# A change to a kernel

A Trainium2 kernel in raw Bass. Each change is traced through the code before it is run; then its result is given, and at the end why.

## The inputs

From the reference program:

~~~python
kernel_name = 'mk_seq_postln_d1_jaxref_r4_c45933'
_drawn_inputs = setup_inputs
def setup_inputs(seed: int=0):
    np.random.seed(seed)
    _w = jnp.asarray
    def _L0_attn_setup():
        import jax, jax.numpy as jnp
        import numpy as np
        K_FACTOR = 0.5
        key = jax.random.key(seed)
        k1, k2, k3, k4 = jax.random.split(key, 4)
        B, S, H, I = (1, 512, 1024, 2752)
        x = jax.random.normal(k1, (B, S, H), dtype=jnp.float32)
        w_gate = jax.random.normal(k2, (I, H), dtype=jnp.float32) * 0.02
        w_up = jax.random.normal(k3, (I, H), dtype=jnp.float32) * 0.02
        w_down = jax.random.normal(k4, (H, I), dtype=jnp.float32) * 0.02
        return {'x': x, 'w_gate': w_gate, 'w_up': w_up, 'w_down': w_down}
    _L0_attn_in = _L0_attn_setup()
    def _L0_ffn_setup():
        import jax, jax.numpy as jnp
        import numpy as np
        LORA_SCALING = 1.0 / 2.0
        def _qlora_linear(x, wq, A, B):
            w = jnp.tile(wq, (1, 4))
            base = x @ w.T
            lora = x @ A.T @ B.T
            return base + lora * LORA_SCALING
        key = jax.random.key(seed)
        ks = jax.random.split(key, 10)
        d, h, r = (1024, 2752, 2)
        return {'x': jax.random.normal(ks[0], (16, 1, d), dtype=jnp.float32), 'w1q': jax.random.normal(ks[1], (h, d // 4), dtype=jnp.float32) * 0.02, 'a1': jax.random.normal(ks[2], (r, d), dtype=jnp.float32) * 0.02, 'b1': jax.random.normal(ks[3], (h, r), dtype=jnp.float32) * 0.02, 'w3q': jax.random.normal(ks[4], (h, d // 4), dtype=jnp.float32) * 0.02, 'a3': jax.random.normal(ks[5], (r, d), dtype=jnp.float32) * 0.02, 'b3': jax.random.normal(ks[6], (h, r), dtype=jnp.float32) * 0.02, 'w2q': jax.random.normal(ks[7], (d, h // 4), dtype=jnp.float32) * 0.02, 'a2': jax.random.normal(ks[8], (r, h), dtype=jnp.float32) * 0.02, 'b2': jax.random.normal(ks[9], (d, r), dtype=jnp.float32) * 0.02}
    _L0_ffn_in = _L0_ffn_setup()
    _d = {'L0_attn_x': _L0_attn_in['x'], 'L0_attn_w_gate': _L0_attn_in['w_gate'], 'L0_attn_w_up': _L0_attn_in['w_up'], 'L0_attn_w_down': _L0_attn_in['w_down'], 'L0_ffn_w1q': _L0_ffn_in['w1q'], 'L0_ffn_a1': _L0_ffn_in['a1'], 'L0_ffn_b1': _L0_ffn_in['b1'], 'L0_ffn_w3q': _L0_ffn_in['w3q'], 'L0_ffn_a3': _L0_ffn_in['a3'], 'L0_ffn_b3': _L0_ffn_in['b3'], 'L0_ffn_w2q': _L0_ffn_in['w2q'], 'L0_ffn_a2': _L0_ffn_in['a2'], 'L0_ffn_b2': _L0_ffn_in['b2']}
    _x0 = _d['L0_attn_x']
    _d['L0_attn_x'] = jax.random.normal(jax.random.fold_in(jax.random.key(seed), 1), (2, 1024, 1024), dtype=_x0.dtype)
    del _x0
    return _d
def setup_inputs(seed=0):
    import zlib
    import numpy as np
    out = dict(_drawn_inputs(seed))
    spreads = {}
    factors = {'L0_ffn_a1': 8.0,
     'L0_ffn_b1': 8.0,
     'L0_ffn_a3': 8.0,
     'L0_ffn_b3': 8.0,
     'L0_ffn_a2': 8.0,
     'L0_ffn_b2': 8.0}
    for name, (base, spread) in spreads.items():
        noise = np.random.default_rng([zlib.crc32(name.encode()), seed]).standard_normal(out[name].shape)
        drawn = base * np.exp(spread * noise) if base else spread * noise
        out[name] = jnp.asarray(drawn.astype(out[name].dtype))
    for name, factor in factors.items():
        out[name] = (out[name] * factor).astype(out[name].dtype)
    return out
~~~

## The kernel

This version passes the check below. Parts that the changes do not touch are left out, as marked.

~~~python
from contextlib import ExitStack
import concourse.bass as bass
from concourse import mybir
F32 = mybir.dt.float32
F32R = mybir.dt.float32r
I8 = mybir.dt.int8
I32 = mybir.dt.int32
ALU = mybir.AluOpType
ACT = mybir.ActivationFunctionType
AX = mybir.AxisListType
P = 128
TOK, H, I = 2048, 1024, 2752
TB = 512
NB = TOK // TB
NT = TB // P
KH = H // P
CW = 512
WIDTHS = (CW, CW, CW, CW, 384, 320)
NJ = len(WIDTHS)
FIRST = [sum(WIDTHS[:j]) for j in range(NJ)]
assert sum(WIDTHS) == I
EW = 344
KEEP_FROM = I // 2
NC = -(-I // P)
TAIL = I - (NC - 1) * P
SQ = 32
GROUPS = P // SQ
RING = 5
SETS = [list(range(FIRST[j] // P, -(-(FIRST[j] + WIDTHS[j]) // P))) for j in range(NJ)]
ROUNDS = 6
BIG = 1.0e30
EPS = 1e-5
NG = NJ * KH
ND = 2 * NC
Y_ROWS = NT * H // TB
YC = NC - Y_ROWS
J_Y = next(j for j in range(NJ) if SETS[j][-1] >= YC)
J_ORDER = list(range(J_Y, NJ)) + list(range(J_Y - 1, -1, -1))
D_ORDER = [c for j in J_ORDER for c in SETS[j][::-1]]
Y_USED = 2 * (NC - SETS[J_Y][0])
assert TAIL == P // 2 and sorted(D_ORDER) == list(range(NC))
J_LAST = [J_Y - 1] + [j for j in J_ORDER if j != J_Y - 1]
D_LAST = [c for j in J_LAST for c in SETS[j][::-1]]
Y_USED_LAST = Y_USED + 2 * len(SETS[J_Y - 1])
XF_BANKS = ((4, 6, 5), (2, 3, 7), (5, 6, 7))
FOLDED = [(0, 0), (0, 1), (1, 0), (1, 1), (0, 2), (1, 2), (2, 0), (2, 1), (2, 2)]
Q4 = 4
HQ = H // Q4
KQ = HQ // P
IQ = I // Q4
CQ = -(-IQ // P)
LASTQ = IQ - (CQ - 1) * P
PAIR = 2 * LASTQ
R = 2
LORA = 0.5
STEPS = (CQ - 1) * Q4 + Q4 // 2
IB = (CQ - 1) * Q4 * P + Q4 // 2 * PAIR
T2 = PAIR
LR = T2 + R
assert T2 % 32 == 0 and LR <= P
NW2 = 2 * CQ
UP = 32
QUAD = (0, UP, 2 * UP, 3 * UP)
LX = QUAD[-1] + 3 * R
PAIRS = STEPS // 2
FOLDS = 2 * CQ
SENT_0 = (16, 20, 24, 32, 36, 43)
CAST_0 = (21, 25, 29, 37, 41, 47)
A_AT, A_LAST = (8, 11, 12, 13), (6, 8, 10, 12)
TOKENS_AT, TOKENS_LAST = (14, 15, 21, 24), (13, 14, 21, 25)
STORE_AT, STORE_LAST = (19, 22, 30, 31), (19, 23, 28, 32)
def sent_at(b, n):
    first = SENT_0 if b == 0 else [KH * (j + 2) - 1 for j in range(NJ)]
    at = [(j, n - f) for j, f in enumerate(first)]
    twos = {2: (0, 1), 3: (2, 3)}
    ones = {2: (0,), 3: (1,), 4: (2,), 5: (3,)}
    return [(j, k, (twos if b == 0 or j == NJ - 1 else ones).get(k, ())) for j, k in at if 0 <= k < GROUPS + 2]
def cast_at(b, n):
    first = CAST_0 if b == 0 else [KH * (j + 2) + (6 if j < NJ - 1 else 4) for j in range(NJ)]
    return [(j, n - f) for j, f in enumerate(first) if f <= n < f + NT]
def width(j):
    return WIDTHS[j]
def d_order(b):
    return D_ORDER if b < NB - 1 else D_LAST
def gate_at(b):
    return 0 if b == 0 else 2 * NG + (2 * NG + ND) * (b - 1)
def up_at(b):
    return NG if b == 0 else gate_at(b) + NG + ND
def down_at(b):
    return gate_at(b + 1) + (NG if b < NB - 1 else 0)
LAST_D = down_at(NB - 1)
USED2 = LAST_D + ND
def rows_of(c):
    return P if c < CQ - 1 else PAIR
def rows2_of(c):
    return P if c < CQ - 1 else LR
def steps_of(c):
    return Q4 if c < CQ - 1 else Q4 // 2
def number(h, p, bb):
    return 2 * PAIRS * h + 2 * p + bb
def ends(p):
    return p % 2 == 1 or p == PAIRS - 1
def place(m):
    c = m // Q4
    return c, m - Q4 * c, rows_of(c)
class Steps:
    def __init__(self, eng, sem):
        self.eng, self.sem, self.base, self.n, self.outer = eng, sem, 0, 0, []
    def mark(self, ins):
        ins.then_inc(self.sem, 1)
        self.n += 1
        return self
    def done(self):
        self.eng.wait_ge(self.sem, self.base + self.n)
    def done_apart(self, passed):
        self.done()
        self.eng.sem_inc(passed, 1)
    def loop(self, i, per):
        self.outer.append((self.base, self.n))
        self.base, self.n = self.base + self.n + i * per, 0
    def end(self, per, count):
        assert self.n == per, (self.n, per)
        base, n = self.outer.pop()
        self.base, self.n = base, n + per * count
def program(nc, xT, xtok, wg, wu, wd, w13, w2, a13, arow, a2, b1, b3, out):
    x1 = nc.dram_tensor("x1", (NB, P, NT, H), F32, kind="Internal").ap()
    folded = nc.dram_tensor("folded", (3, P, NT * HQ), F32, kind="Internal").ap()
    turning = nc.dram_tensor("turning", (NB, NJ, P, NT * CW), F32, kind="Internal").ap()
    with ExitStack() as ctx:
        def sem(name):
            return ctx.enter_context(nc.semaphore(name))
        room = 212600
        arena = ctx.enter_context(nc.sbuf_tensor("arena", [P, room], I8))
        start = nc.sbuf_base - room if nc.sbuf_base >= room else 0
        at = {"next": start}
        def sb(name, shape, dt, size, offset=None):
            n = size
            for d in shape[1:]:
                n *= d
            o = at["next"] if offset is None else offset
            if offset is None:
                at["next"] = -(-(o + n) // 32) * 32
                assert at["next"] <= start + room, (name, at["next"] - start)
            at[name] = o
            return nc.alloc_sbuf_tensor_at(name, shape, dt, offset=o)
        v = sb("v", [P, NT, I], F32, 4)
        hTh = sb("hTh", [P, NC * TB], F32R, 4)
        hTl = sb("hTl", [P, NC * TB], F32R, 4)
        squares = sb("squares", [P, NC * TB], F32, 4, offset=at["hTh"])
        landed = sb("landed", [P, NC * TB], F32, 4, offset=at["hTl"])
        s0 = sb("s0", [P, NT * I], F32, 4, offset=at["hTh"])
        w0 = sb("w0", [P, NT * I], F32, 4, offset=at["hTl"])
        xTh = sb("xTh", [P, KH, TB], F32R, 4)
        xTl = sb("xTl", [P, KH, TB], F32R, 4)
        wh = sb("wh", [P, RING * CW], F32R, 4)
        wl = sb("wl", [P, RING * CW], F32R, 4)
        x_in_place = sb("x_in_place", [P, KH, TB], F32, 4, offset=at["xTl"])
        w_in_place = sb("w_in_place", [P, RING * CW], F32, 4, offset=at["wl"])
        sgn = sb("sgn", [P, NT, I], I8, 1)
        junkd = sb("junkd", [P, I], I8, 1)
        junka = sb("junka", [P, I // 2], I8, 1)
        ident = sb("ident", [P, P], F32, 4)
        y = sb("y", [P, NT, H], F32, 4, offset=at["hTh"] + YC * TB * 4)
        scr = sb("scr", [P, I // 2], F32, 4)
        mags = sb("mags", [P, NT, NJ], F32, 4)
        tc = sb("tc", [P, 2, NT], F32, 4)
        lc = sb("lc", [P, 2, NT], F32, 4)
        hc = sb("hc", [P, 2, NT], F32, 4)
        le = sb("le", [P, 2, NT], F32, 4)
        qa = sb("qa", [P, 2, NT], F32, 4)
        qb = sb("qb", [P, 2, NT], F32, 4)
        negt = sb("negt", [P, NT], F32, 4)
        ssum = sb("ssum", [P, 2, 2], F32, 4)
        sadd = sb("sadd", [P, 2], F32, 4)
        cand = sb("cand", [P, 16], F32, 4)
        top8 = sb("top8", [P, 8], F32, 4)
        pick = sb("pick", [P, 8], F32, 4)
        iota8 = sb("iota8", [P, 8], F32, 4)
        flag = sb("flag", [P, 1], F32, 4)
        bit = sb("bit", [P, NT], I32, 4)
        taken = sb("taken", [P, NT], I32, 4)
        carry = sb("carry", [P, 1], F32, 4)
        stats = sb("stats", [P, NT, 2, 6], F32, 4)
        mv = sb("mv", [P, NT, 2], F32, 4)
        ve = sb("ve", [P, NT], F32, 4)
        mhalf = sb("mhalf", [P, NT], F32, 4)
        rstd = sb("rstd", [P, NT], F32, 4)
        nbias = sb("nbias", [P, NT], F32, 4)
        dots = sb("dots", [P, NB - 1, NT, 2, R], F32, 4)
        xt = (sb("xt0", [P, H], F32, 4, offset=at["scr"]), sb("xt1", [P, H], F32, 4, offset=at["junkd"]))
        assert at["junkd"] + 4 * H <= at["ident"]
        junkx = sb("junkx", [P, H], I8, 1, offset=at["scr"] + 4 * H)
        assert at["scr"] + 5 * H <= at["mags"]
        over = {"at": at["v"]}
        def put(name, shape, dt):
            n = 4
            for d in shape[1:]:
                n *= d
            o = over["at"]
            over["at"] = -(-(o + n) // 32) * 32
            return sb(name, shape, dt, 4, offset=o)
        w2h = put("w2h", [P, CQ, H], F32R)
        b13 = put("b13", [P, IB], F32R)
        a13s = put("a13s", [P, KH, LX], F32)
        a2raw = put("a2raw", [P, STEPS, R], F32)
        split_b = put("split_b", [P, 2], F32)
        split_x = put("split_x", [P, 2], F32)
        rep = put("rep", [P, 2, NT, P], F32)
        assert over["at"] <= at["hTh"]
        over["at"] = at["xTh"]
        w2l = put("w2l", [P, CQ, H], F32R)
        w2_in_place = sb("w2_in_place", [P, CQ, H], F32, 4, offset=at["w2l"])
        xa = put("xa", [P, 2, H], F32)
        assert over["at"] <= at["wh"]
        over["at"] = at["hTh"]
        xsh = put("xsh", [P, 2, KQ, TB], F32R)
        xsl = put("xsl", [P, 2, KQ, TB], F32R)
        lx = put("lx", [P, 2, TB], F32R)
        acc = put("acc", [P, 2, R, TB], F32)
        assert over["at"] <= at["y"]
        over["at"] = at["hTl"]
        hq0h = put("hq0h", [P, CQ, TB], F32R)
        hq0l = put("hq0l", [P, CQ, TB], F32R)
        hq1h = put("hq1h", [P, CQ, TB], F32R)
        w13l = put("w13l", [P, 2, 2, 512], F32R)
        assert over["at"] <= at["xTh"]
        over["at"] = at["wh"]
        hq1l = put("hq1l", [P, CQ, TB], F32R)
        w13h = put("w13h", [P, 2, 2, 512], F32R)
        assert over["at"] <= at["sgn"]
        hqh, hql = (hq0h, hq1h), (hq0l, hq1l)
        fold = (sb("fold0", [P, CQ, TB], F32, 4, offset=at["hq0l"]), sb("fold1", [P, CQ, TB], F32, 4, offset=at["hq1l"]))
        w13_in_place = sb("w13_in_place", [P, 2, 2, 512], F32, 4, offset=at["w13l"])
        ya = (sb("ya0", [P, 2, H], F32, 4, offset=at["w13l"]), sb("ya1", [P, 2, H], F32, 4, offset=at["w13h"]))
        over["at"] = at["sgn"]
        x1T = put("x1T", [P, 2, KH, P], F32)
        xf = put("xf", [P, KQ, P], F32)
        rep2 = put("rep2", [P, NT, P], F32)
        assert over["at"] <= at["ident"]
        over["at"] = at["sgn"]
        sg = put("sg", [P, 2, TB], F32)
        h2 = put("h2", [P, 2, TB], F32)
        over["at"] = at["sgn"]
        braw = put("braw", [P, IB], F32)
        assert over["at"] <= at["ident"]
        over["at"] = at["scr"]
        rest = put("rest", [P, TB], F32)
        sel = put("sel", [P, R, LR], F32)
        assert over["at"] <= at["mags"]
        halves = sb("halves", [P, KH // 2, P], F32, 4, offset=at["rest"])
        def down_done(name, h):
            c = (at[name] - at[h]) // (TB * 4)
            assert c <= YC
            return LAST_D + 2 * (NC - c)
        def y_tile(b, t):
            return ya[t // 2][:, t % 2, :] if b % 2 == 0 else y[:, t, :]
        psum = ctx.enter_context(nc.psum_tensor("banks", [P, 8, 512], F32))
        banks = [psum[:, i, :] for i in range(8)]
        raw_in = [sem(f"raw_in{i}") for i in range(RING)]
        w13_in = [[sem(f"w13_in{i}{w}") for w in range(2)] for i in range(2)]
        x_raw = [sem(f"x_raw{i}") for i in range(KH)]
        x_hi, x_lo = sem("x_hi"), sem("x_lo")
        w2_raw = [sem(f"w2_raw{i}") for i in range(NW2)]
        w2_hi, w2_lo = sem("w2_hi"), sem("w2_lo")
        hi_done, lo_done, pe_used = sem("hi_done"), sem("lo_done"), sem("pe_used")
        g_done, g_freed = sem("g_done"), sem("g_freed")
        u0_copied, w0_ready = sem("u0_copied"), sem("w0_ready")
        u_done, u_freed = sem("u_done"), sem("u_freed")
        squares_done, t_hi, t_lo = sem("squares_done"), sem("t_hi"), sem("t_lo")
        t_out = sem("t_out")
        t_in = [sem(f"t_in{i}") for i in range(2)]
# ... lines 272 to 285 left out
        a_in, tok_done, xf_out, xf_in = sem("a_in"), sem("tok_done"), sem("xf_out"), sem("xf_in")
# ... lines 287 to 297 left out
        FRONT, BACK = slice(0, NT - 1), slice(NT - 1, NT)
        def ring(n, cols=CW):
            return slice(n % RING * CW, n % RING * CW + cols)
        J_A = next(j for j in range(NJ) if FIRST[j] + width(j) > I - H)
        def in_chunk(j, t):
            o = NT * FIRST[j] + t * width(j)
            return slice(o, o + width(j))
        def cols(j):
            return slice(FIRST[j], FIRST[j] + width(j))
        def h_part(h, j, g):
            n = len(SETS[j]) * P
            o = SETS[j][0] * TB + g * n
            return h[:, o:o + n]
        def h_tile(h, c, g):
            j = next(j for j in range(NJ) if c in SETS[j])
            m = c - SETS[j][0]
            return h_part(h, j, g)[:, m * P:(m + 1) * P]
        @block.sync
        def _(sp):
            def load(n, src, cols):
                if n >= RING:
                    sp.wait_ge(pe_used, n - RING + 1)
                sp.sem_inc(passed_sp, 1)
                sp.dma_start(w_in_place[:, ring(n, cols)], src).then_inc(raw_in[n % RING], 16)
            def load_gu(w, base, i):
                load(base + i, w[i, :, 0:width(i // KH)], width(i // KH))
            def load_x(b, k):
                if b:
                    sp.wait_ge(pe_used, gate_at(b) - KH + k + 1)
                sp.sem_inc(passed_sp, 1)
                sp.dma_start(x_in_place[:, k, :], xT[b, :, k * TB:(k + 1) * TB]).then_inc(x_raw[k], 16)
# ... lines 329 to 343 left out
            def load_a_row(b, c):
                sp.wait_ge(squares_done, NT * NJ * b)
                sp.sem_inc(passed_sp, 1)
                sp.dma_start(v[:, c, I - H:I], arow[:, c, :]).then_inc(a_in, 16)
            def load_tokens(b, t):
                n = NT * b + t
                sp.wait_ge(x1_out, 16 * NT * (b + 1))
                if n >= 2:
                    sp.sem_inc(passed_sp, 1)
                    sp.wait_ge(xf_out, 16 * (n - 1))
                sp.sem_inc(passed_sp, 1)
                sp.dma_start(xt[n % 2][:, :], x1[b, :, t, :]).then_inc(xt_in[n % 2], 16)
            def store_folded(b, t):
                n = NT * b + t
                sp.wait_ge(tok_done, n + 1)
                sp.sem_inc(passed_sp, 1)
                sp.dma_start(folded[b, :, t * HQ:(t + 1) * HQ], xt[n % 2][:, 0:HQ]).then_inc(xf_out, 16)
            def tokens_at(b, i, a_at, store_at, load_at):
                if i in a_at:
                    load_a_row(b, a_at.index(i))
                if i in store_at:
                    store_folded(b - 2, store_at.index(i))
                if i in load_at:
                    load_tokens(b - 2, load_at.index(i))
            def load_gate(b):
                for i in range(NG):
                    load_gu(wg, gate_at(b), i)
                    if b >= 2:
                        tokens_at(b, i, A_AT, STORE_AT, TOKENS_AT)
                    if b == 1:
                        send_squares(0, i)
# ... lines 375 to 381 left out
            def load_up(b):
                for i in range(NG):
                    load_gu(wu, up_at(b), i)
                    if b:
                        send_squares(b, i)
                    if b < NB - 1 and i >= NG - 3:
                        load_x(b + 1, i - (NG - 3))
            def load_d(b, d):
                c, n = d_order(b)[d // 2], d % 2
                load(down_at(b) + d, wd[c * P:(c + 1) * P, n * 512:(n + 1) * 512], CW)
            def x_tiles(b):
                sp.wait_ge(pe_used, down_at(b) + (Y_USED if b < NB - 1 else Y_USED_LAST))
                sp.sem_inc(passed_sp, 1)
                sp.dma_start(y[:, :, :], xtok[b, :, :, :]).then_inc(x_in, 16)
# ... lines 396 to 404 left out
            def load_w2(d):
                rows = rows2_of(d // 2)
                sp.dma_start(w2_in_place[0:rows, d // 2, (d % 2) * 512:(d % 2 + 1) * 512],
                             w2[d // 2, 0:rows, (d % 2) * 512:(d % 2 + 1) * 512]).then_inc(w2_raw[d], 16)
            def load_small():
                sp.wait_ge(t_hi, NT * NJ * NB)
                sp.dma_start(a13s[:, :, :], a13).then_inc(small_in, 16)
                sp.dma_start(a2raw[:, :, :], a2).then_inc(small_in, 16)
            def load_b(g, half):
                sp.wait_ge(b_zero, 1)
                for i, src in ((0, b1), (1, b3)):
                    r0 = UP * (2 * half + i) + R * g
                    sp.dma_start(braw[r0:r0 + R, :], src).then_inc(b_in, 16)
            def load_xa(b, t):
                sp.wait_ge(x1_out, 16 * NT * (b + 1))
                sp.sem_inc(passed_sp, 1)
                if t < 2:
                    sp.wait_ge(xf_turned, (6, 9)[t])
                else:
                    sp.wait_ge(x1t_done, t - 1)
                sp.sem_inc(passed_sp, 1)
                sp.dma_start(xa[:, (t + 1) % 2, :], x1[b, :, t, :]).then_inc(xa_in[t % 2], 16)
            def load_xf(b):
                sp.wait_ge(xf_out, 16 * NT * (b + 1))
                sp.sem_inc(passed_sp, 1)
                if b == 2:
                    sp.wait_ge(xf_turned, 2)
                    sp.sem_inc(passed_sp, 1)
                sp.dma_start(xa[:, b % 2, :], folded[b, :, :]).then_inc(xf_in, 16)
            def load_13(h, p):
                n = PAIRS * h + p
                if n >= 2:
                    sp.wait_ge(w13_used, n - 1)
                else:
                    sp.wait_ge(pe_used, LAST_D + Y_USED_LAST)
                if h and p < 2:
                    sp.sem_inc(passed_sp, 1)
                    sp.wait_ge(out_done, 16 * NT * (2 * h - 1))
                for w in range(2):
                    sp.sem_inc(passed_sp, 1)
                    sp.dma_start(w13_in_place[:, n % 2, w, :], w13[p, w, :, :]).then_inc(w13_in[n % 2][w], 16)
# ... lines 446 to 458 left out
            for d in range(ND):
                load_d(NB - 1, d)
                send_squares(NB - 1, NG + d)
                tokens_at(NB, d, A_LAST, STORE_LAST, TOKENS_LAST)
                if d == 5:
                    sp.wait_ge(pe_used, LAST_D)
# ... lines 465 to 502 left out
            def less(hi, lo, landed, done):
                nc.gpsimd.tensor_tensor(lo, landed, hi.bitcast(F32), ALU.subtract).then_inc(done, 1)
            def low(n, hi, lo, landed):
                pool.wait_ge(hi_done, n + 1)
                less(hi, lo, landed, lo_done)
            def low_gu(base, i):
                s = ring(base + i, width(i // KH))
                low(base + i, wh[:, s], wl[:, s], w_in_place[:, s])
            def low_x(b, k):
                pool.wait_ge(x_hi, KH * b + k + 1)
                less(xTh[:, k, :], xTl[:, k, :], x_in_place[:, k, :], x_lo)
            def low_d(b, d):
                n = down_at(b) + d
                s = ring(n)
                if d_order(b)[d // 2] < NC - 1:
                    low(n, wh[:, s], wl[:, s], w_in_place[:, s])
                else:
                    pool.wait_ge(lo_done, n)
                    low(n, wh[TAIL:P, s], wh[TAIL:P, s], w_in_place[TAIL:P, s])
                    pool.wait_ge(lo_done, n + 1)
            def gate_times_up(j, t):
                w = w0[:, in_chunk(j, t)]
                pool.wait_ge(u0_copied, 4 * j + t + 1)
                nc.gpsimd.tensor_tensor(w, w, s0[:, in_chunk(j, t)], ALU.mult).then_inc(w0_ready, 1)
            def low_gate(b):
                for i in range(NG):
                    if b and i < KH:
                        low_x(b, i)
                    low_gu(gate_at(b), i)
                    if b == 1 and KH <= i < KH + NT:
                        gate_times_up(NJ - 1, i - KH)
            def inv_std(n, whole=slice(0, NT)):
                pool.wait_ge(ve_ready, n + 1)
                nc.gpsimd.tensor_tensor(rstd[:, whole], ve[:, whole], mhalf[:, whole], ALU.pow).then_inc(rstd_ready, 1)
# ... lines 537 to 557 left out
            def low_13(h, p):
                n = PAIRS * h + p
                for w in range(2):
                    pool.wait_ge(w13_hi, 2 * n + w + 1)
                    less(w13h[:, n % 2, w, :], w13l[:, n % 2, w, :], w13_in_place[:, n % 2, w, :], w13_lo)
            def low_q(h, c, bb):
                rows = rows_of(c)
                pool.wait_ge(qh_done, FOLDS * h + 2 * c + bb + 1)
                nc.gpsimd.tensor_tensor(hql[bb][0:rows, c, :], fold[bb][0:rows, c, :], hqh[bb][0:rows, c, :].bitcast(F32),
                                        ALU.subtract).then_inc(ql_done, 1)
            def pairs(h):
                for p in range(PAIRS):
                    if p < PAIRS - 1:
                        low_13(h, p + 1)
                    if p and ends(p - 1):
                        low_q(h, (p - 1) // 2, 1)
                    if ends(p):
                        low_q(h, p // 2, 0)
                low_q(h, CQ - 1, 1)
# ... lines 577 to 589 left out
            def high(landed, count, hi, piece):
                act.wait_ge(landed, count)
                nc.scalar.copy(hi, piece).then_inc(hi_done, 1)
            def high_ring(n, cols):
                high(raw_in[n % RING], 16 * (n // RING + 1), wh[:, ring(n, cols)], w_in_place[:, ring(n, cols)])
            def high_gu(base, i):
                high_ring(base + i, width(i // KH))
            def high_d(b, d):
                high_ring(down_at(b) + d, CW)
            def high_x(b, k):
                act.wait_ge(x_raw[k], 16 * b + 16)
                nc.scalar.copy(xTh[:, k, :], x_in_place[:, k, :]).then_inc(x_hi, 1)
            def evac(b, j):
                if b >= 2 and j == J_A:
                    act.wait_ge(tok_done, NT * (b - 1))
                for t in range(NT):
                    if t < NT - 1:
                        act.wait_ge(g_done, 3 * NJ * b + 3 * j + t + 1)
                    else:
                        act.wait_ge(pe_used, gate_at(b) + KH * (j + 1))
                    if b == 1:
                        act.wait_ge(u_freed, 8 + 4 * j + t + 1)
                    dst = s0[:, in_chunk(j, t)] if b == 0 else v[:, t, cols(j)]
                    nc.scalar.activation(dst, banks[2 * t + j % 2][:, 0:width(j)], ACT.Silu).then_inc(g_freed, 1)
            def gate(b):
                for j in range(NJ):
                    for i in range(KH):
                        if j == 0:
                            high_x(b, i)
                        high_gu(gate_at(b), KH * j + i)
                        if i == 2 and j:
                            evac(b, j - 1)
                        if b >= 2:
                            turned(b - 1, NG + KH * j + i)
# ... lines 624 to 638 left out
            def turned(b, n):
                for j, g in cast_at(b, n):
                    if g == 0:
                        act.wait_ge(t_in[j % 2], 16 * GROUPS * (NJ // 2 * b + j // 2 + 1))
                    nc.scalar.copy(h_part(hTh, j, g), h_part(landed, j, g)).then_inc(t_hi, 1)
            def up(b):
                for j in range(NJ):
                    for i in range(KH):
                        high_gu(up_at(b), KH * j + i)
                        turned(b, KH * j + i)
                    if j == 1:
                        norm(b - 1)
            def norm(b):
                act.wait_ge(nb_ready, b + 1)
                for t in range(NT):
                    norm_tile(t, y[:, t, :])
                for t in range(NT):
                    send_tile(b, t, y[:, t, :], x1[b, :, t, :], x1_out)
            def norm_tile(t, whole):
                nc.scalar.activation(whole, whole, ACT.Identity, scale=rstd[:, t:t + 1],
                                     bias=nbias[:, t:t + 1]).then_inc(norm_done, 1)
            def send_tile(n, t, whole, dst, sent):
                act.wait_ge(norm_done, NT * n + t + 1)
                act.dma_start(dst, whole).then_inc(sent, 16)
            def norm_x1(b, t):
                norm_tile(t, y[:, t, :])
                send_tile(b, t, y[:, t, :], x1[b, :, t, :], x1_out)
            def norm_out(b, t):
                norm_tile(t, y_tile(b, t))
                send_tile(NB + b, t, y_tile(b, t), out[b, :, t, :], out_done)
            def copy_u(j):
                for t in range(NT):
                    if t < NT - 1:
                        act.wait_ge(u_done, 3 * j + t + 1)
                    else:
                        act.wait_ge(pe_used, up_at(0) + KH * (j + 1))
                    nc.scalar.copy(w0[:, in_chunk(j, t)], banks[2 * t + j % 2][:, 0:width(j)]).then_inc(u0_copied, 1)
            def up_0(i):
                high_gu(up_at(0), i)
                if i % KH == 2 and i >= KH:
                    copy_u(i // KH - 1)
# ... lines 680 to 689 left out
            def gate_1():
                for j in range(NJ):
                    for i in range(KH):
                        if j == 0:
                            high_x(1, i)
                        high_gu(gate_at(1), KH * j + i)
                        if i == 2 and j:
                            evac(1, j - 1)
                        if i == 2 and j == 0:
                            copy_u(NJ - 1)
                        turned(0, KH * j + i)
            def down_then_up(b):
                for d in range(3):
                    high_d(b - 1, d)
                    if b == 1:
                        turned(0, NG + d)
                evac(b, NJ - 1)
                high_d(b - 1, 3)
                ahead = iter(range(4, ND))
                search(b, lambda: high_d(b - 1, next(ahead)), (0, 2, 2, 1, 1, 1))
                for d in ahead:
                    high_d(b - 1, d)
                up(b)
# ... lines 713 to 729 left out
            def high_13(h, p):
                n = PAIRS * h + p
                for w in range(2):
                    act.wait_ge(w13_in[n % 2][w], 16 * (n // 2 + 1))
                    if n == 0 and w == 0:
                        act.wait_ge(pe_used, USED2)
                    nc.scalar.copy(w13h[:, n % 2, w, :], w13_in_place[:, n % 2, w, :]).then_inc(w13_hi, 1)
            def high_xf(b, k):
                act.wait_ge(xf_turned, FOLDED.index((b, k)) + 1)
                nc.scalar.copy(xsh[:, b % 2, k, :], banks[XF_BANKS[b][k]]).then_inc(xs0_hi, 1)
            def turned_x(i):
                act.wait_ge(x1t_done, i + 1)
                if i >= 2:
                    act.wait_ge(t1_done, i - 1)
                    act.wait_ge(l_fold, i - 1)
                for n in range(2):
                    nc.scalar.copy(x1T[:, i % 2, 4 * n:4 * n + 4, :].rearrange("p k t -> p (k t)"), banks[5 + n])\
                        .then_inc(x1t_ready, 1)
            def high_q(h, c, bb):
                rows = rows_of(c)
                act.wait_ge(f_done, FOLDS * h + 2 * c + bb + 1)
                nc.scalar.copy(hqh[bb][0:rows, c, :], fold[bb][0:rows, c, :]).then_inc(qh_done, 1)
# ... lines 752 to 809 left out
        def _(dve):
            st = Steps(dve, dve_s)
            es = Steps(dve, exact_s)
            EXACT = 2 + 31 * (5 + NT) + NT + 1 + NT * (1 + 7 * (I // EW))
            V = nc.vector
# ... lines 815 to 817 left out
            def step(ins):
                st.mark(ins)
            def take_gate_0():
                for j in range(NJ):
                    for t in range(NT):
                        dve.wait_ge(g_freed, 8 + 4 * j + t + 1)
                        s = s0[:, in_chunk(j, t)]
                        step(V.scalar_tensor_tensor(out=v[:, t, cols(j)], in0=s, scalar=-1.0, in1=s,
                                                    op0=ALU.mult, op1=ALU.max, accum_out=mags[:, t, j:j + 1]))
            def take_gate(b, j):
                for t in range(NT):
                    dve.wait_ge(g_freed, 8 + 4 * NJ * b + 4 * j + t + 1)
                    s = v[:, t, cols(j)]
                    step(V.tensor_scalar(sgn[:, t, cols(j)], s, 0.0, 2.0, ALU.is_ge, ALU.mult))
                    st.done()
                    step(V.scalar_tensor_tensor(out=s, in0=s, scalar=-1.0, in1=s, op0=ALU.mult, op1=ALU.max,
                                                accum_out=mags[:, t, j:j + 1]))
# ... lines 835 to 849 left out
            def say_probe():
                st.done()
                V.tensor_scalar(negt[:], tc[:, 0, :], -1.0, None, ALU.mult).then_inc(probe, 1)
# ... lines 853 to 865 left out
            def search(b):
# ... lines 867 to 895 left out
                Q = I // 2
# ... lines 897 to 983 left out
            def take_down(b1, n):
                dve.wait_ge(x_in, 16 * (b1 + 1))
                for t in range(NT):
                    if t < NT - 1:
                        dve.wait_ge(d_done, 6 * b1 + 3 * n + t + 1)
                    else:
                        dve.wait_ge(pe_used, down_at(b1) + ND - 1 + n)
                    s = y[:, t, n * 512:(n + 1) * 512]
                    V.tensor_tensor(s, banks[2 * t + n][:, :], s, ALU.add).then_inc(d_evac, 1)
                dve.wait_ge(d_evac, 8 * b1 + 4 * (n + 1))
            def norm_sums(n, tile, tiles=range(NT), whole=slice(0, NT)):
                for t in tiles:
                    for i in range(2):
                        step(V.bn_stats(stats[:, t, i, :], tile(t)[:, i * 512:(i + 1) * 512]))
                    st.done_apart(passed_dve)
                    step(V.bn_aggr(mv[:, t, :], stats[:, t, :, :].rearrange("p n s -> p (n s)")))
                if tiles[-1] == whole.stop - 1:
                    st.done()
                    if n:
                        dve.wait_ge(norm_done, NT * min(n, 2 * NB - 1))
                        dve.sem_inc(passed_dve, 1)
                    V.tensor_scalar(ve[:, whole], mv[:, whole, 1], EPS, None, ALU.add).then_inc(ve_ready, 1)
            def norm_bias(n, whole=slice(0, NT)):
                dve.wait_ge(rstd_ready, n + 1)
                V.scalar_tensor_tensor(out=nbias[:, whole], in0=mv[:, whole, 0], scalar=-1.0, in1=rstd[:, whole], op0=ALU.mult,
                                       op1=ALU.mult).then_inc(nb_ready, 1)
            def masked(b, j):
                for t in range(NT):
                    s, g = v[:, t, cols(j)], sgn[:, t, cols(j)]
                    st.done()
                    step(V.scalar_tensor_tensor(out=s, in0=s, scalar=tc[:, 0, t:t + 1], in1=s, op0=ALU.is_ge,
                                                op1=ALU.mult))
                    st.done()
                    step(V.scalar_tensor_tensor(out=s, in0=g, scalar=-1.0, in1=s, op0=ALU.add, op1=ALU.mult))
# ... lines 1018 to 1055 left out
            def turned(b, j):
                for g in range(NT):
                    dve.wait_ge(t_hi, NT * (NJ * b + j) + g + 1)
                    V.tensor_tensor(h_part(hTl, j, g), h_part(landed, j, g), h_part(hTh, j, g).bitcast(F32),
                                    ALU.subtract).then_inc(t_lo, 1)
            def mask_w0(j):
                for t in range(NT):
                    w = w0[:, in_chunk(j, t)]
                    dve.wait_ge(w0_ready, 4 * j + t + 1)
                    V.scalar_tensor_tensor(out=w, in0=v[:, t, cols(j)], scalar=tc[:, 0, t:t + 1], in1=w,
                                           op0=ALU.is_ge, op1=ALU.mult).then_inc(u_freed, 1)
# ... lines 1067 to 1098 left out
            def fill(part, value):
                step(V.memset(part, value))
                st.done()
# ... lines 1102 to 1115 left out
            def replicate(to, b):
                for i in range(2):
                    for g in range(3):
                        part = to[:, :, 2 * UP * i:2 * UP * (i + 1)].rearrange("p t (w c) -> p t w c", w=2)
                        V.tensor_copy(part[:, :, :, R * g:R * (g + 1)], dots[:, b, :, :, :]).then_inc(rep_ready, 1)
# ... lines 1121 to 1134 left out
            def low_xf(b, k):
                dve.wait_ge(xs0_hi, 2 * b + k + 1)
                V.tensor_tensor(xsl[:, b % 2, k, :], banks[XF_BANKS[b][k]], xsh[:, b % 2, k, :].bitcast(F32), ALU.subtract)\
                    .then_inc(xs0_ready, 1)
# ... lines 1139 to 1198 left out
            def sums_done():
                st.done()
                dve.sem_inc(acc_ready, 1)
            def low_rank_h(b):
                hi, lo = hqh[b % 2][T2:LR, CQ - 1, :], hql[b % 2][T2:LR, CQ - 1, :]
                dve.wait_ge(t2_done, b + 1)
                if b >= 2:
                    dve.wait_ge(e_done, 2 * NT * (b - 1))
                st.done()
                step(V.tensor_copy(hi, banks[4][T2:LR, :]))
                st.done()
                V.tensor_tensor(lo, banks[4][T2:LR, :], hi.bitcast(F32), ALU.subtract).then_inc(t2_ready, 1)
            def take_out(b, t):
                if t == 0:
                    dve.wait_ge(y_in[b % 2], (32, 16)[b % 2] * (b // 2 + 1))
                for n in range(2):
                    dve.wait_ge(e_done, 2 * NT * b + 2 * t + n + 1)
                    s = y_tile(b, t)[:, n * 512:(n + 1) * 512]
                    V.tensor_tensor(s, banks[2 * (t % 2) + n][:, :], s, ALU.add).then_inc(e_evac, 1)
            def pairs(h):
                for p in range(PAIRS):
                    for bb in range(2):
                        pair(h, p, bb)
                        if p == PAIRS - 1:
                            sums_done()
# ... lines 1224 to 1260 left out
            def three(dst, ah, al, bh, bl, start, stop):
                nc.tensor.matmul(dst, ah, bh, start=start, stop=False)
                nc.tensor.matmul(dst, ah, bl, start=False, stop=False)
                return nc.tensor.matmul(dst, al, bh, start=False, stop=stop)
# ... lines 1265 to 1280 left out
            def silu_taken(b, n):
                pe.wait_ge(g_freed, 4 * NJ * (b + 1) + n)
                pe.sem_inc(passed_pe, 1)
            def copied(n):
                pe.wait_ge(u0_copied, n)
            def taken_up(b, n):
                pe.wait_ge(u_freed, 8 + 4 * NJ * b + n)
                pe.sem_inc(passed_pe, 1)
            def gate(b):
                def freed(j, t):
                    if b and j < 2:
                        taken_up(b - 1, 4 * (NJ - 2 + j) + t + 1)
                    pe.wait_ge(g_freed, 4 * NJ * b + 4 * j + t + 1)
                for j in range(NJ):
                    chunk(b, gate_at(b), j, g_done, lambda t: freed(j, t), j == 0)
            def gate_1():
                def freed(j, t):
                    if j < 2:
                        copied(4 * (NJ - 2 + j) + t + 1)
                    else:
                        pe.wait_ge(g_freed, 4 * NJ + 4 * j + t + 1)
                for j in range(NJ):
                    chunk(1, gate_at(1), j, g_done, lambda t: freed(j, t), j == 0)
            def up_0():
                for j in range(NJ):
                    chunk(0, up_at(0), j, u_done,
                          lambda t: silu_taken(0, 4 * j + t + 1) if j < 2 else copied(4 * (j - 2) + t + 1))
            def up(b):
                def waits(j, t):
                    if j < 2:
                        pe.wait_ge(d_evac, 8 * (b - 1) + 4 * j + t + 1)
                        pe.sem_inc(passed_pe, 1)
                    pe.wait_ge(u_freed, 4 * NJ * b + 4 * j + t + 1)
                for j in range(NJ):
                    chunk(b, up_at(b), j, u_done, lambda t: waits(j, t))
# ... lines 1316 to 1367 left out
            def turn_x(i):
                pe.wait_ge(xa_in[i % 2], 16 * (i // 2 + 1))
                if i == 0:
                    pe.wait_ge(xs0_ready, 3 * KQ)
                else:
                    pe.wait_ge(x1t_ready, 2 * i)
                for k in range(KH):
                    ins = nc.tensor.transpose(banks[5 + k // 4][:, (k % 4) * P:(k % 4 + 1) * P],
                                              xa[:, (i + 1) % 2, k * P:(k + 1) * P], ident[:, :])
                ins.then_inc(x1t_done, 1)
            def low_rank(i):
                t = i
                pe.wait_ge(x1t_ready, 2 * (i + 1))
                pe.sem_inc(passed_pe, 1)
                if t == 0:
                    pe.wait_ge(l_ready, 3)
                    pe.sem_inc(passed_pe, 1)
                for k in range(KH):
                    ins = nc.tensor.matmul(banks[7][0:LX, t * P:(t + 1) * P], a13s[:, k, :], x1T[:, i % 2, k, :],
                                           start=k == 0, stop=k == KH - 1)
                ins.then_inc(t1_done, 1)
# ... lines 1389 to 1443 left out
            def low_rank_h(b):
                pe.wait_ge(acc_ready, b + 1)
                pe.sem_inc(passed_pe, 1)
                if b % 2 == 0:
                    pe.wait_ge(s_done, number(b // 2, PAIRS - 1, 1) + 1)
                else:
                    pe.wait_ge(t2_ready, b)
                pe.sem_inc(passed_pe, 1)
                for r in range(R):
                    ins = nc.tensor.matmul(banks[4][0:LR, :], sel[:, r, :], acc[:, b % 2, r, :], start=r == 0, stop=r == R - 1)
                ins.then_inc(t2_done, 1)
            def down_2(b):
                h, bb = b // 2, b % 2
                def bank_waits(t):
                    if bb == 0 and t < 2:
                        pe.wait_ge(h_done, number(h, PAIRS - 1, 0) + 1)
                    else:
                        pe.wait_ge(e_evac, 2 * (NT * b + t - 1))
                    pe.sem_inc(passed_pe, 1)
                def product(t, n, c):
                    rows, w, tt = rows2_of(c), slice(n * 512, (n + 1) * 512), slice(t * P, (t + 1) * P)
                    ins = three(banks[2 * (t % 2) + n][:, :], hqh[bb][0:rows, c, tt], hql[bb][0:rows, c, tt], w2h[0:rows, c, w],
                                w2l[0:rows, c, w], c == 0, c == CQ - 1)
                    if c == CQ - 1:
                        ins.then_inc(e_done, 1)
                def all_but_last(t, n):
                    for c in range(CQ - 1):
                        product(t, n, c)
                def turn_next(t):
                    if b == 0 and t == 0:
                        for k in range(KQ + 1):
                            turn_folded(2, k)
                    if b == 1:
                        turn_x(t)
                def low_rank_next(t):
                    if b == 1:
                        low_rank(t)
# ... lines 1481 to 1520 left out
def kernel(L0_attn_x, L0_attn_w_gate, L0_attn_w_up, L0_attn_w_down, L0_ffn_w1q, L0_ffn_a1, L0_ffn_b1, L0_ffn_w3q,
# ... lines 1522 to 1526 left out
    def turned(a):
        return np.ascontiguousarray(np.asarray(a).T)
    xT = np.ascontiguousarray(x.reshape(NB, TB, KH, P).transpose(0, 3, 2, 1)).reshape(NB, P, KH * TB)
    xtok = np.ascontiguousarray(x.reshape(NB, NT, GROUPS, SQ, H).transpose(0, 1, 3, 2, 4)).reshape(NB, P, NT, H)
    def by_piece(w):
        w = np.asarray(w).T.reshape(KH, P, I)
        out = np.zeros((NG, P, CW), w.dtype)
        for j in range(NJ):
            out[KH * j:KH * (j + 1), :, :width(j)] = w[:, :, FIRST[j]:FIRST[j] + width(j)]
        return out
    def by_step(a):
        rest = a.shape[1:]
        a = a.reshape(Q4, IQ, *rest)
        out = np.zeros((CQ, Q4, P, *rest), a.dtype)
        out[:CQ - 1] = a[:, :(CQ - 1) * P].reshape(Q4, CQ - 1, P, *rest).swapaxes(0, 1)
        flat = out[CQ - 1].reshape(Q4 * P, *rest)
        for q in range(Q4):
            at = q * LASTQ
            flat[at:at + LASTQ] = a[q, (CQ - 1) * P:]
        return out.reshape(CQ, Q4 * P, *rest)
# ... lines 1547 to 1552 left out
    def low_b(b):
        return np.ascontiguousarray(by_step(np.asarray(b)).reshape(CQ * Q4 * P, R)[:IB].T)
# ... lines 1555 to 1576 left out
    aps = [nc.dram_tensor(n, a.shape, F32, kind="ExternalInput").ap() for n, a in arrays.items()]
    o = nc.dram_tensor("out_y", (NB, P, NT, H), F32, kind="ExternalOutput").ap()
# ... lines 1579 to 1583 left out
~~~

## The check

Each version is built for the chip and then run in the instruction-level simulator with its race detector on. The run must end, and the outputs must be finite and agree with the reference within bounds. A version can fail by a data race, a semaphore race, a deadlock, NaN or inf, wrong values, a read of memory that it has not written, or a refusal by the build. The simulator fills memory that was never written with NaN and refuses most reads of bytes that still belong to an earlier tile.

## Change 1, to the kernel above

~~~diff
--- before.py
+++ after.py
@@ -67,8 +67,8 @@
 SENT_0 = (16, 20, 24, 32, 36, 43)
 CAST_0 = (21, 25, 29, 37, 41, 47)
 A_AT, A_LAST = (8, 11, 12, 13), (6, 8, 10, 12)
-TOKENS_AT, TOKENS_LAST = (14, 15, 21, 24), (13, 14, 21, 25)
-STORE_AT, STORE_LAST = (19, 22, 30, 31), (19, 23, 28, 32)
+TOKENS_AT, TOKENS_LAST = (14, 15, 21, 24), (13, 14, 25, 28)
+STORE_AT, STORE_LAST = (19, 22, 30, 31), (22, 25, 30, 35)
 def sent_at(b, n):
     first = SENT_0 if b == 0 else [KH * (j + 2) - 1 for j in range(NJ)]
     at = [(j, n - f) for j, f in enumerate(first)]
~~~

### Trace

1. The diff has one hunk.
   - `TOKENS_LAST` goes from (13, 14, 21, 25) to (13, 14, 25, 28).
   - `STORE_LAST` goes from (19, 23, 28, 32) to (22, 25, 30, 35).
   - Both feed `tokens_at(NB, d, A_LAST, STORE_LAST, TOKENS_LAST)` on the sync queue. They touch `xt0`/`xt1`, `folded`, `xf_out`, `tok_done` and `xt_in`. No shape or size changes.

2. Ranges. NC = 22, so ND = 44 and d runs 0..43. Index 35 is inside, so all four stores and all four loads are still issued. With b = NB = 4 the callee receives block 2, so n = 8, 9, 10, 11.

3. Issue order by hand. `tokens_at` tests `if i in a_at`, then `if i in store_at`, then `if i in load_at`.
   - Before: load 8 (d=13), load 9 (14), store 8 (19), load 10 (21), store 9 (23), load 11 (25), store 10 (28), store 11 (32).
   - After: load 8 (13), load 9 (14), store 8 (22), store 9 (25), load 10 (25), load 11 (28), store 10 (30), store 11 (35).
   - Store 9 now precedes load 10; at d = 25 both fire, store first.

4. Can the in-order sync queue wait for itself? Store 8 needs `tok_done` 9 and its load went out at 13. Store 9 needs 10, with its load at 14. Store 10 needs 11, with its load at 25. Store 11 needs 12, with its load at 28. Every store follows its own load. Load 10 needs `xf_out` 144 with stores 0..9 issued, and load 11 needs 160 with the same ten issued. No self-cycle exists here.

5. Can the later loads block PE through the vector queue? `load` at d = 28 waits for `pe_used` of 24 pieces in this phase. D_LAST runs 11..8, 15..12, 18..16, 21..19, 7..0, so d = 22 and 23 use chunk 21 of j = 5, which needs `t_lo`. If DVE took token 11 before `turned(3, 5)`, a cycle would arise. The DVE main order is left out, so this stays open. The casts for j = 5 fall at n = 60..63, which is d = 12..15, well ahead of token 11.

6. What does load 10 wait for? `sp.wait_ge(xf_out, 16 * (n - 1))` with n = 10 asks for 144. Stores 0..7 supply 128, and the wait is meant to say that store 8 has finished reading `xt[0]`, since 10 % 2 = 0. Each store does `.then_inc(xf_out, 16)`.
   - Before, only stores 0..8 had been issued at that wait, at most 144, so 144 meant all of them.
   - After, stores 0..9 are issued, at most 160. The value 144 can come from store 8 alone, from store 9 alone, or from parts of both.

7. Does anything force store 8 to finish before store 9 is issued? `store_folded` waits only `tok_done, n + 1` before its `dma_start`. Tile 9 uses `xt[1]`, loaded at d = 14, so its `tok_done` needs no word from store 8. Between d = 22 and d = 25 the printed waits are `pe_used` ones from `load`; `send_squares` has nothing in that range, as the last n at which it sends is 58 (d = 10). `passed_sp` increments are the sequencer's own and carry no completion of a DMA. The Trainium skill's DMA page states that completion is not FIFO per issuing engine, and that two DMAs in flight on one semaphore let the later one's early increments fill the count. That is this case.

8. Consequence for data: load 10 writes all of `xt0`, while store 8 reads `xt[0][:, 0:HQ]`. With the count met by store 9, nothing orders that write after that read. The ambiguous wait comes first in the chain; the overwrite follows from it.

9. The neighbours. Load 8 waits for 112 and load 9 for 128. Both counts lie within the eight stores of earlier blocks, and the unchanged tables keep those positions. Load 11 waits for 160 with exactly ten stores issued, so it means all ten. Store 10 follows at 30. `load_xf(2)` asks for 192, the total of twelve. Block 2 and block 3 gate phases use `STORE_AT` and `TOKENS_AT`, unchanged: load 2 at 21 precedes store 1 at 22, and load 3 at 24 precedes store 2 at 30. Only the last phase is altered.

10. Weighing. The ambiguous `xf_out` wait of load 10 is present on every schedule, because two unordered stores are outstanding against one threshold. The possible cycle of step 5 depends on unseen order and would come later, at d = 28. The forecast is a semaphore race on `xf_out` at d = 25, with the `xt0` overwrite as its data-side shadow.

Verdict before the run: it fails with a semaphore race (chance of passing: 5 in 100).

### Result

The version failed with a semaphore race.

~~~text
SemaphoreRace: SP (I-2322) waits for semaphore $182 xf_out >= 144, which can be met by SP (I-2305) (incremented it to 144) and also by SP (I-2318) (incremented it to 160): on hardware the wait may pass after either.
~~~

## Trying a fix

Steps 6 and 7 found this. The wait for `xf_out` >= 144 is load 10's; I-2305 is store 8 and I-2318 is store 9, whose `STORE_LAST` entry 25 fires first. A repair must issue store 9 after load 10. Other printed entries keep that order.

~~~diff
--- before.py
+++ after.py
@@ -69,5 +69,5 @@
 A_AT, A_LAST = (8, 11, 12, 13), (6, 8, 10, 12)
 TOKENS_AT, TOKENS_LAST = (14, 15, 21, 24), (13, 14, 25, 28)
-STORE_AT, STORE_LAST = (19, 22, 30, 31), (22, 25, 30, 35)
+STORE_AT, STORE_LAST = (19, 22, 30, 31), (22, 26, 30, 35)
 def sent_at(b, n):
     first = SENT_0 if b == 0 else [KH * (j + 2) - 1 for j in range(NJ)]
~~~

At load 10 only stores 0 to 8 are issued, so 144 means all nine. Store 9 at 26 precedes load 11 at 28, whose 160 means all ten. No increment is added or lost. The risk is in unprinted lines: store 11 at 35 may fall behind a wait for all twelve stores, or the vector queue may hold a token ahead of work that the tensor queue needs. A pass is likely. Chance of passing: 83 in 100.

The patched version passed the check.

The run confirms that load 10's wait is unambiguous once store 9 goes out at d = 26; the patched version was not run on a chip. The patch cures the fault and gives up only store 9's slot at 25; both later loads and the other three later stores stay. "A repair must issue store 9 after load 10" is too strong: with store 9 still first, a wait for all ten issued stores would also be unambiguous.

## Why change 1 failed

The rule is the one behind the Trainium skill's DMA page as step 7 uses it: a wait on a shared count speaks for one DMA only when the threshold equals all the increments issued before it, when the extra ones are ordered after the counted ones, or when the waiting engine already knows the increments that meet it.

Before the change, load 10 at 21 preceded store 9 at 23. After it, 144 no longer shows that store 8 has finished reading `xt[0]` when load 10 is issued; within one ring the later write comes after the earlier read (not run).

The trace in hindsight. The forecast was right. Steps 6 and 7 decided it.

The counts hold when recounted: ND = 44, chunk 21 at d = 22 and 23, casts for j = 5 at d = 12 to 15, last `send_squares` at d = 10.

Step 5 rested on the left-out vector order. The patched version keeps load 11 at 28 and passes, so the suspected cycle is not there. Step 7 spoke of printed waits, since lines after `if d == 5:` are left out; the message settles that no other wait orders the two stores. Step 8's "nothing orders that write after that read" is too strong: packets of the two DMAs in one ring are ordered that way, and only packets on different engines are not. Step 9 gave no protecting line for load 8's wait for 112, but that position is unchanged and passes.

To carry over. When DMA issue slots move on a queue and several DMAs share one counting semaphore, list the increments already issued at each wait. The threshold must equal their total, unless the extra ones are ordered after the counted ones or the waiting engine already knows the increments that meet it, and a shared slot must be resolved by the order of the `if` tests.
